# A change to a kernel

A Trainium2 kernel in raw Bass. Each change is traced through the code before it is run; then its result is given, and at the end why.

## The inputs

From the reference program:

~~~python
kernel_name = 'mk_decoder_postln_d1_seqx_r8_44c269'
~~~

The reference program's inputs, by name, type and shape:

~~~text
x: float32 [32, 64, 256]
ctx_512: float32 [32, 64, 64]
L0_attn_Wq: float32 [192, 256]
L0_attn_Wk: float32 [192, 256]
L0_attn_Wv: float32 [384, 256]
L0_attn_Wa: float32 [6, 256]
L0_attn_Wb: float32 [6, 256]
L0_attn_A_log: float32 [6]
L0_attn_dt_bias: float32 [6]
L0_attn_conv_q_w: float32 [192, 1, 4]
L0_attn_conv_k_w: float32 [192, 1, 4]
L0_attn_conv_v_w: float32 [384, 1, 4]
L0_attn_Wg: float32 [384, 256]
L0_attn_norm_w: float32 [64]
L0_attn_Wo: float32 [256, 384]
L0_xattn_q_norm_w: float32 [256]
L0_xattn_k_norm_w: float32 [64]
L0_xattn_w_out: float32 [256, 256]
L0_ffn_wa: float32 [256, 16]
L0_ffn_rg: float32 [16, 256, 128]
L0_ffn_rgb: float32 [16, 128]
L0_ffn_rw1: float32 [16, 256, 128]
L0_ffn_rb1: float32 [16, 128]
L0_ffn_rw2: float32 [16, 128, 256]
L0_ffn_rb2: float32 [16, 256]
L0_ffn_sg: float32 [2, 256, 128]
L0_ffn_sgb: float32 [2, 128]
L0_ffn_sw1: float32 [2, 256, 128]
L0_ffn_sb1: float32 [2, 128]
L0_ffn_sw2: float32 [2, 128, 256]
L0_ffn_sb2: float32 [2, 256]
~~~

## The kernel

This version passes the check below. Parts that the changes do not touch are left out, as marked.

~~~python
from contextlib import ExitStack
import numpy as np
import concourse.bass as bass
from concourse import mybir
F32 = mybir.dt.float32
BF16 = mybir.dt.bfloat16
U32 = mybir.dt.uint32
ALU = mybir.AluOpType
ACT = mybir.ActivationFunctionType
AXX = mybir.AxisListType.X
B, T, D = 32, 64, 256
NTOK = B * T
P = 128
NT = NTOK // P
KD = D // P
H, DK, DV = 6, 32, 64
HH = H // 2
KR = HH * DK
HV = H * DV
KSZ = 4
GT = 512
# ... lines 22 to 25 left out
ROWS = [KR] * 4 + [P] * 3
# ... lines 27 to 31 left out
E, SH, F = 16, 2, 128
# ... lines 33 to 37 left out
S_WEIGHT = D + 1
XG, XS, YO, GC, RB = 16, 8, 8, 2, 8
# ... lines 40 to 45 stand in the diff
C_ID = 0
C_LTRI = C_ID + P
# ... lines 48 to 51 left out
C_HM = C_HSEL + 32
# ... lines 53 to 100 left out
W_GB = W_NORM + 1
W_B1 = W_GB + NE
NCOL = W_B1 + NE
def at(count):
    return count + HEAD
def alone(eng):
    eng.nop(nofuse=True)
def over(ap, axis, n):
    ap = ap.unsqueeze(axis)
    shape = list(ap.shape)
    shape[axis] = n
    return ap.to_broadcast(shape)
def build(nc, xt_d, x_d, ctx_d, consts_d, row_d, col_d, wc_d, wg_d, wo_d, wout_d, wa_d, wexp_d, b1_d, b2_d, out_d):
    with ExitStack() as ctx:
# ... lines 115 to 121 left out
        def dma_sem(name):
            return ctx.enter_context(nc.semaphore(name))
# ... lines 124 to 130 left out
        inverse_dr = nc.dram_tensor("inverse_dr", [2, B, NB, BL, H * BL], F32, kind="Internal").ap()
# ... lines 132 to 134 left out
        idb = sb("idb", P, BF16)
        negb = sb("negb", 2 * T, BF16)
        xT = sb("xT", KD * NTOK)
        xn = sb("xn", NT * D)
        arena = sb("arena", 4 * NTOK)
# ... lines 140 to 158 left out
        work = sb("work", 12 * 1024)
        ident = consts[:, C_ID:C_ID + P]
        tmask = consts[:, C_TM:C_TM + T]
        ps = ctx.enter_context(nc.psum_tensor("ps", [P, 8, 512], F32))
        x3 = xn[:].rearrange("p (n d) -> p n d", d=D)
# ... lines 164 to 174 left out
        rq_tab = small[:, 7 * NT * H:7 * NT * H + NT]
        s_cst = dma_sem("weights_and_constants_in")
        s_wg = dma_sem("gate_weights_in")
# ... lines 178 to 184 stand in the diff
        s_att_in = [dma_sem(f"attention_in{b}") for b in range(2)]
        s_cpl_in = dma_sem("couplings_in")
        s_nn_in = dma_sem("inverses_in")
# ... lines 188 to 212 left out
        taps = colp[:, W_TAP:W_TAP + NCH * KSZ].rearrange("p (j k) -> p j k", k=KSZ)
# ... lines 214 to 221 stand in the diff
        s_dmm = counted("pe", "decay_sums_ready")
# ... lines 223 to 226 left out
        s_dg = counted("act", "diagonal_blocks_staged")
        rb_flat = xT[:, 0:H * BL * BL]
        rb = rb_flat.rearrange("p (i h t) -> p h i t", h=H, i=BL)
        nb_flat = xT[:, H * BL * BL:2 * H * BL * BL]
        nb = nb_flat.rearrange("p (i h t) -> p h i t", h=H, i=BL)
        nt_flat = arena[:, 4608:6144]
        tmp = arena[:, 7680:8064].rearrange("p (h n) -> p h n", h=H)
        s_inv = counted("dve", "inversion_step")
        zsel = consts[:, C_HM:C_HM + 2]
        qsel = consts[:, C_HM + 2:C_HM + 4]
        grouped = "p (m h c) -> p m h c"
        att = arena[:, 3072:6144].rearrange("p (u m h t) -> p u m h t", u=2, m=GP, h=H)
        cpl = work[:, 5120:6656].rearrange(grouped, m=GP, h=H)
# ... lines 240 to 247 stand in the diff
        xr = work[:, 10496:11008].rearrange("p (u c) -> p u c", u=2)
# ... lines 249 to 257 stand in the diff
        s_sgr = counted("pool", "gate_scaled")
        s_np = counted("pool", "upper_inverse_spread")
        s_mp = counted("pe", "merge_pe_step")
# ... lines 261 to 268 stand in the diff
            return at(LARGE_KEPT * g + step)
        def of_dve(g, step):
            return at(RIGHT_READY * g + step)
# ... lines 272 to 283 left out
        s_bn = counted("dve", "layernorm_stats_step")
        s_sd = counted("act", "layernorm_scale_step")
        s_rsd = counted("dve", "last_layernorm_scale_ready")
        s_x1 = counted("dve", "first_layernorm_done")
        s_rq = counted("dve", "query_square_mean_ready")
        kx = xT[:, 3072:4096].rearrange("p (u f y g r z c) -> p u f y g r z c", u=2, f=2, y=2, g=2, r=2, z=2)
        def key_block(n):
            flat = arena[:, n * 512:(n + 1) * 512] if n < 6 else work[:, (n - 6) * 512:(n - 5) * 512]
            return flat
# ... lines 293 to 329 left out
        s_ke = counted("act", "softmax_key_blocks_ready")
# ... lines 331 to 431 left out
        def _(sp):
# ... lines 433 to 443 left out
            sp.dma_start(x3, x_d.rearrange("(n p) d -> p n d", p=P)).then_inc(s_xn, 16)
# ... lines 445 to 448 left out
            for j in range(0, NSLOT, 2):
                sp.dma_start(slots_dr[j * P:(j + 2) * P].rearrange("(t p) d -> p t d", p=P), over(zero[:], 1, 2)
                             ).then_inc(s_zero_in, 16)
            sp.wait_ge(s_zero_in, 8 * NSLOT)
            sp.dma_start(slots_dr[:, S_DEST:S_DEST + 2].rearrange("(j p) c -> p j c", p=P).bitcast(U32),
# ... lines 454 to 467 stand in the diff
                                 ).then_inc(s_blk_in, 16)
            for n in range(NT):
                store_matrices(n)
                if 10 <= n < 10 + NB:
                    load_blocks(0, B // 2, [n - 10])
            load_blocks(B // 2, B, range(NB))
            def load_attention(g):
                if g >= 2:
                    sp.wait_ge(s_o, at(GP * (g - 1)))
                sp.dma_start(att[:, g % 2].rearrange("p m h t -> p m (h t)"),
                             mats_dr[GP * g:GP * (g + 1), :, 0:H * T].rearrange("n p c -> p n c")).then_inc(s_att_in[g % 2], 16)
            def load_couplings(g):
                if g >= 1:
                    sp.wait_ge(s_mp, of_pe(g - 1, LARGE_COUPLED))
                sp.dma_start(cpl.rearrange("p m h t -> p m (h t)"),
# ... lines 483 to 521 stand in the diff
            sp.dma_start(wab[:].rearrange("p (k e) -> p k e", k=KD),
# ... lines 523 to 553 left out
        def _(pe):
# ... lines 555 to 629 left out
            def sum_decays(n):
# ... lines 631 to 636 left out
                pe.matmul(ps[:, u, 0:H * T], idb[:], over(negb[:, 0:T], 1, H), start=False, stop=True).then_inc(s_dmm, 1)
            def multiply_keys(n):
# ... lines 639 to 641 left out
                for f in range(2):
                    for s in range(2):
                        c = n * P + 64 * s
                        for h in range(HH):
                            rows = slice(DK * h, DK * h + DK)
                            mm = pe.matmul(ps[64 * s:64 * s + 64, 2 + HH * u + h, 4 * T * f:4 * T * f + 2 * T],
                                           arena[rows, (2 + f) * NTOK + c:(2 + f) * NTOK + c + T], qk[rows, f, :, c:c + T],
# ... lines 649 to 659 left out
            def turn_keys(n):
                pe.wait_ge(s_kx, at(2 * n + 2))
                if n >= 2:
                    pe.wait_ge(s_ke, at(n - 1))
# ... lines 664 to 670 stand in the diff
                turn_keys(n)
# ... lines 672 to 681 stand in the diff
                    for h in range(H):
                        for r, rows in enumerate(quarters):
                            c = 32 * (r % 2)
                            mm = pe.matmul(ps[rows, 4, (m * H + h) * BL:(m * H + h + 1) * BL], cpl[rows, m, h, c:c + 32],
                                           lower_n[rows, m, h, 0:BL], start=True, stop=True)
                mm.then_inc(s_mp, 1)
            def correct_small(g):
# ... lines 689 to 706 stand in the diff
                for a in range(2):
                    for m in range(2):
# ... lines 709 to 735 stand in the diff
                for h in range(H):
                    for s in range(2):
                        r = slice(64 * s, 64 * s + 64)
                        mm = pe.matmul(ps[r, 0, h * DV:(h + 1) * DV], r64[r, g % 2, n % GP, h, :],
                                       vt[r, n * HV + h * DV:n * HV + (h + 1) * DV], start=True, stop=True)
                mm.then_inc(s_w0, 1)
            def attend(n):
                g = n // GP
# ... lines 744 to 747 left out
                for h in range(H):
                    for s in range(2):
                        r = slice(64 * s, 64 * s + 64)
                        mm = pe.matmul(ps[r, 1, h * DV:(h + 1) * DV], att[r, g % 2, n % GP, h, :],
# ... lines 752 to 760 left out
            def project(n):
                pe.wait_ge(s_ote, at(n + 1))
                if n >= 1:
                    pe.wait_ge(s_xr, at(n))
# ... lines 765 to 772 stand in the diff
                if i + 1 < NT:
                    solve(i + 1)
                if 2 <= i < NT + 2:
                    project(i - 2)
# ... lines 777 to 784 stand in the diff
                if n >= 1:
# ... lines 786 to 791 left out
            def score(n):
# ... lines 793 to 795 left out
                for r in range(4):
                    pe.matmul(ps[:, r, 0:4 * T], idb[:], over(causb, 1, 4), start=True, stop=False)
                for f in range(2):
                    for s in range(2):
                        q = slice(64 * s, 64 * s + 64)
                        for r in range(4):
                            rows = slice(32 * r, 32 * r + 32)
# ... lines 803 to 943 left out
            def next_experts(j):
                _, found = nc.values_load_multi_w_load_instructions(
# ... lines 946 to 973 left out
        def _(act):
# ... lines 975 to 983 left out
            def first_tap(g, j):
                act.wait_ge(s_proj, at(NCH * g + j + 1))
                act.wait_ge(s_silu, at(bank_free(j, g)))
                act.activation(ybuf[0:ROWS[j], BANK[j], :], ps[0:ROWS[j], BANK[j], :], ACT.Copy,
                               scale=taps[0:ROWS[j], j, KSZ - 1:KSZ]).then_inc(s_tap0, 1)
# ... lines 989 to 1000 left out
            def keep_values(g, j):
                act.wait_ge(s_vtr, at(3 * g + j + 1))
                act.activation(
                    vt[:, bass.ds(SPG * HV * g, SPG * HV)].rearrange("p (m c) -> p m c", m=SPG)[:, :, j * P:(j + 1) * P],
                    ps[:, 6, :].rearrange("p (m c) -> p m c", m=SPG), ACT.Copy).then_inc(s_vev, 1)
# ... lines 1006 to 1018 left out
            act.wait_ge(s_zero, at(2))
            act.wait_ge(s_kd, at(2))
            act.activation(rk, rk, ACT.Sqrt, bias=eps, scale=1.0 / CKV).then_inc(s_ka, 1)
# ... lines 1022 to 1042 left out
            act.activation(a_t, a_t, ACT.Exp, scale=-1.0).then_inc(s_gk, 1)
            act.activation(b_t, ab3[:, :, H:2 * H], ACT.Exp, scale=-1.0).then_inc(s_gk, 1)
            act.activation(rowp[:, R_ALOG:R_ALOG + H], rowp[:, R_ALOG:R_ALOG + H], ACT.Exp).then_inc(s_gk, 1)
            act.wait_ge(s_gk, at(1))
            act.activation(a_t, a_t, ACT.Ln, bias=1.0).then_inc(s_gk, 1)
            act.wait_ge(s_gd, at(5))
            act.activation(nk3, n23[:, :, H:2 * H], ACT.Ln).then_inc(s_gk, 1)
            act.activation(rq3, n23[:, :, 0:H], ACT.Ln, scale=float(DK)).then_inc(s_gk, 1)
            act.wait_ge(s_gk, at(6))
            act.activation(tab(T_NK), tab(T_NK), ACT.Exp, scale=0.5).then_inc(s_gk, 1)
            act.activation(tab(T_RQ), tab(T_RQ), ACT.Exp, scale=-0.5).then_inc(s_gk, 1)
            def decay_factors(n):
                act.wait_ge(s_dmm, at(n + 1))
                if n >= 2:
                    act.wait_ge(s_mat, at(n - 1))
# ... lines 1058 to 1067 stand in the diff
                    decay_factors(n + 1)
                stage_diagonal(n)
            act.wait_ge(s_zero, at(3))
            act.wait_ge(s_mat, at(NT))
            act.wait_ge(s_kp, at(16))
            def spread_keys(n):
                if n >= 2:
                    act.wait_ge(s_kt, at(n - 1))
                heads = krope[:, n * CKV:(n + 1) * CKV].rearrange("p (f g c) -> p f g c", f=2, g=2)
                for z in range(2):
# ... lines 1078 to 1092 stand in the diff
                if g >= 2:
                    act.wait_ge(s_w0, at(GP * (g - 1)))
                act.activation(r64[:, g % 2, :, :, 0:32], upper_n, ACT.Copy, scale=qsel[:, 0:1]).then_inc(s_ma, 1)
# ... lines 1096 to 1103 stand in the diff
            def square_heads(n):
                act.wait_ge(s_og, at(n + 1))
# ... lines 1106 to 1108 left out
            def head_scales(n):
                act.wait_ge(s_ms, at(n + 1))
                act.activation(ms[:, n % 2, :], ms[:, n % 2, :], ACT.Ln, bias=eps, scale=1.0 / DV).then_inc(s_rms, 1)
# ... lines 1112 to 1114 left out
                act.activation(rs[:, n % 2, :], ms[:, n % 2, :], ACT.Exp, scale=-0.5).then_inc(s_rms, 1)
            def keep_heads(n):
                act.wait_ge(s_ot, at(n + 1))
                if n >= 2:
                    act.wait_ge(s_xo, at(n - 1))
# ... lines 1120 to 1133 stand in the diff
                if 0 <= i < NT:
                    square_heads(i)
# ... lines 1136 to 1141 left out
                g, k = divmod(i + 5, GP)
                if g < NGP and k == 0:
                    keep_small(g)
                if g < NGP and k == 1:
# ... lines 1146 to 1151 stand in the diff
                    act.wait_ge(s_sc, at(n - 1))
                act.activation(qT[:, n % 2].rearrange("p f n -> p (f n)"), turned_in[:, 0:D], ACT.Copy).then_inc(s_qe, 1)
            def exponentials(n):
                act.wait_ge(s_sub, at(n + 1))
                row = prob[:, n % 2].rearrange("p r h k -> p (r h k)")
                act.activation(row, row, ACT.Exp, scale=rq_tab[:, n:n + 1]).then_inc(s_exp, 1)
            def keep_exponentials(n):
                for f in range(2):
# ... lines 1160 to 1162 left out
                    act.activation(probT[:, n % 2, f, :], ps[:, 5, :], ACT.Copy).then_inc(s_pte, 1)
            def invert_sums(n):
# ... lines 1165 to 1167 left out
                act.activation(rsum[:, n % 2, :], attended[:, D:2 * D], ACT.Ln).then_inc(s_ln, 1)
                act.wait_ge(s_ln, at(n + 1))
                act.activation(rsum[:, n % 2, :], rsum[:, n % 2, :], ACT.Exp, scale=-1.0).then_inc(s_rr2, 1)
            def second_scale(n):
# ... lines 1172 to 1174 left out
                act.activation(rs2[:, n % 2, :], mv2[:, n % 2, 1:2], ACT.Ln, bias=eps).then_inc(s_r2, 1)
                act.wait_ge(s_r2, at(2 * n + 1))
                act.activation(rs2[:, n % 2, :], rs2[:, n % 2, :], ACT.Exp, scale=-0.5).then_inc(s_r2, 1)
            def keep_tokens(n):
                act.wait_ge(s_x2t, at(n + 1))
# ... lines 1180 to 1186 stand in the diff
            act.wait_ge(s_rqa, at(2))
            for i in range(NT + 3):
# ... lines 1189 to 1201 left out
            act.activation(elog_flat, logits, ACT.Exp, scale=-1.0).then_inc(s_el, 1)
            def keep_weights(g):
                act.wait_ge(s_lgt, at(g + 1))
                act.activation(combT[:, g * GT:(g + 1) * GT], ps[:, 4 + g, :], ACT.Copy).then_inc(s_lt, 1)
            def stage_rows(m):
                act.activation(xst[:, 4 * m:4 * m + 4, :, 0:D], over(x3[:, 4 * m:4 * m + 4, :], 2, 2), ACT.Copy).then_inc(s_xst, 1)
# ... lines 1208 to 1210 left out
            for g in range(NG):
                for e in range(SH):
# ... lines 1213 to 1216 left out
                    act.activation(hbuf[:, e, :], ps[:, e, :], ACT.Gelu,
                                   bias=colp[:, E + e + W_GB:E + e + W_GB + 1]).then_inc(s_ge, 1)
# ... lines 1219 to 1223 left out
            def keep_rows(j):
                act.wait_ge(s_xgt, at(j + 1))
                act.wait_ge(s_hh, at(j - 1))
                act.activation(xgT[:, j % 2].rearrange("p k n -> p (k n)"), ps[:, j % 2, 0:D], ACT.Copy).then_inc(s_xge, 1)
# ... lines 1228 to 1231 left out
            def keep_products(j):
                act.wait_ge(s_yt, at(j + 1))
                act.wait_ge(s_yo, at(j - 1))
                act.activation(yTb[:, j % 2, :], ps[:, 4 + j % 2, 0:P], ACT.Copy).then_inc(s_yte, 1)
# ... lines 1236 to 1248 left out
            def last_rows(c):
                act.wait_ge(s_nb, at(c + 1))
                for t in range(GC):
                    n = GC * c + t
                    act.activation(ob[:, n, :], x3[:, n, :], ACT.Identity, scale=ri3[:, c, t:t + 1],
                                   bias=nb3[:, c, t:t + 1]).then_inc(s_ob, 1)
# ... lines 1255 to 1260 left out
        def _(dve):
# ... lines 1262 to 1292 left out
            dve.memset(eps, 1e-5).then_inc(s_zero, 1)
            dve.memset(eps16, HD * 1e-5).then_inc(s_zero, 1)
# ... lines 1295 to 1300 left out
            dve.tensor_tensor(ctx3, ctx3, over(rk, 2, CKV), ALU.mult).then_inc(s_kd, 1)
# ... lines 1302 to 1310 left out
            dve.tensor_tensor(g_t, ab3[:, :, 0:H], over(rowp[:, R_DT:R_DT + H], 1, NT), ALU.add).then_inc(s_gd, 1)
# ... lines 1312 to 1322 left out
            dve.scalar_tensor_tensor(g_t, g_t, -1.0, over(rowp[:, R_ALOG:R_ALOG + H], 1, NT),
# ... lines 1324 to 1326 left out
            dve.reciprocal(c_t, c_t).then_inc(s_gd, 1)
# ... lines 1328 to 1344 stand in the diff
            dve.wait_ge(s_kmm, at(NT))
            dve.memset(nb_flat, 0.0).then_inc(s_inv, 1)
            dve.wait_ge(s_inv, at(1))
# ... lines 1348 to 1353 stand in the diff
                prod = tmp[:, :, 0:t * w].rearrange("p h (i c) -> p h i c", i=t)
                dve.wait_ge(s_inv, at(2 + 2 * k))
                dve.tensor_tensor(prod, over(rb[:, :, 0:t, t], 3, w), over(nb[:, :, t, t:BL], 2, t), ALU.mult).then_inc(s_inv, 1)
                dve.wait_ge(s_inv, at(3 + 2 * k))
                dve.tensor_tensor(nb[:, :, 0:t, t:BL], nb[:, :, 0:t, t:BL], prod, ALU.subtract).then_inc(s_inv, 1)
# ... lines 1359 to 1390 stand in the diff
                part = sg[:, n * HV:(n + 1) * HV]
                dve.tensor_tensor(part, ps[:, 1, 0:HV], part, ALU.mult).then_inc(s_og, 1)
# ... lines 1393 to 1398 left out
            def add_residual(n):
# ... lines 1400 to 1402 left out
                dve.tensor_tensor(xr[:, n % 2, :], ps[:, 3, 0:D], x3[:, n, :], ALU.add).then_inc(s_xr, 1)
            def row_moments(n):
# ... lines 1405 to 1423 stand in the diff
                if 2 <= i < NT + 2:
# ... lines 1425 to 1431 left out
                g, k = divmod(i + 5, GP)
# ... lines 1433 to 1441 stand in the diff
                dve.wait_ge(s_mx, at(n + 1))
                if n >= 2:
                    dve.wait_ge(s_pt, at(2 * (n - 1)))
                dve.tensor_tensor(prob[:, n % 2], scores, over(mxs[:, n % 2], 3, T), ALU.subtract).then_inc(s_sub, 1)
# ... lines 1446 to 1451 left out
            def add_softmax(n):
                dve.wait_ge(s_xp, at(n + 1))
                row = x3[:, n, :]
# ... lines 1455 to 1460 left out
                dve.bn_aggr(mv2[:, n % 2, :], bn2[:, n % 2, :]).then_inc(s_bn2, 1)
            def second_norm(n):
                dve.wait_ge(s_r2, at(2 * n + 2))
                row = x3[:, n, :]
                dve.tensor_scalar(row, row, mv2[:, n % 2, 0:1], rs2[:, n % 2, :], ALU.subtract, ALU.mult).then_inc(s_x2, 1)
# ... lines 1466 to 1549 left out
            def next_biases(j):
                _, found = nc.values_load_multi_w_load_instructions(
# ... lines 1552 to 1612 left out
        def _(pool):
# ... lines 1614 to 1617 left out
            def square_channels(g):
                for j in range(4):
                    pool.wait_ge(s_silu, at(NCH * g + j + 1))
                    pool.wait_ge(s_ss, at(g))
                    src = arena[0:KR, bass.ds(g * GT + j * NTOK, GT)]
# ... lines 1623 to 1659 left out
            for n in range(NT):
                if n >= 2:
                    pool.wait_ge(s_dmm, at(n - 1))
                pool.tensor_tensor(gst[:, n % 2], over(small[:, n * H + T_G * NT * H:n * H + T_G * NT * H + H], 2, T),
                                   over(tmask, 1, H), ALU.mult).then_inc(s_gst, 1)
# ... lines 1665 to 1667 left out
            def scale_values(n):
                part = vt[:, n * HV:(n + 1) * HV].rearrange("p (h t) -> p h t", h=H)
                pool.tensor_tensor(part, part, over(small[:, n * H + T_NK * NT * H:n * H + T_NK * NT * H + H], 2, DV),
                                   ALU.mult).then_inc(s_vs, 1)
            def scale_gate(n):
                part = sg[:, n * HV:(n + 1) * HV].rearrange("p (h t) -> p h t", h=H)
                pool.tensor_tensor(part, part, over(small[:, n * H + T_RQ * NT * H:n * H + T_RQ * NT * H + H], 2, DV),
                                   ALU.mult).then_inc(s_sgr, 1)
            def norm_heads(n):
                pool.wait_ge(s_rms, at(2 * n + 2))
                part = sg[:, n * HV:(n + 1) * HV].rearrange("p (h t) -> p h t", h=H)
                pool.tensor_tensor(part, part, over(rs[:, n % 2, :], 2, DV), ALU.mult).then_inc(s_og2, 1)
            def spread_upper(g):
                pool.wait_ge(s_nn_in, 32 * (g + 1))
                if g >= 1:
                    pool.wait_ge(s_ma, of_act(g - 1, LEFT_READY))
                    pool.wait_ge(s_md, of_dve(g - 1, RIGHT_READY))
                pool.tensor_tensor(upper_n.rearrange("p m h (z c) -> p (m h) z c", z=2),
                                   over(nn[:, 0].rearrange("p m h c -> p (m h) c"), 2, 2),
                                   over(over(zsel, 1, GP * H), 3, BL), ALU.mult).then_inc(s_np, 1)
            for n in range(NT // 2):
                scale_values(n)
            pool.wait_ge(s_inv, at(2 * BL))
# ... lines 1691 to 1694 left out
            scale_gate(0)
# ... lines 1696 to 1705 stand in the diff
            def rotate_queries(n):
# ... lines 1707 to 1709 left out
                row = x3[:, n, :]
# ... lines 1711 to 1717 left out
            def block_values(n):
                if n >= 2:
                    pool.wait_ge(s_pv, at(n - 1))
                pool.tensor_tensor(vblk[:, n % 2].rearrange("p s g (z c) -> p (s g) z c", z=2),
                                   over(vdup[:, n].rearrange("p s (g c) -> p (s g) c", g=NKV), 2, 2),
# ... lines 1723 to 1738 left out
            pool.tensor_tensor(comb[:, :, 0:E], pick, over(best[:, 5], 2, E), ALU.mult).then_inc(s_cmb, 1)
            pool.tensor_tensor(comb2, pick2, over(best[:, 6], 2, E), ALU.mult).then_inc(s_cmb, 1)
# ... lines 1741 to 1801 left out
~~~

## The check

Each version is built for the chip and then run in the instruction-level simulator with its race detector on. The run must end, and the outputs must be finite and agree with the reference within bounds. A version can fail by a data race, a semaphore race, a deadlock, NaN or inf, wrong values, a read of memory that it has not written, or a refusal by the build. The simulator fills memory that was never written with NaN and refuses most reads of bytes that still belong to an earlier tile.

## Change 1, to the kernel above

~~~diff
--- before.py
+++ after.py
@@ -40,6 +40,7 @@
 BL = 16
 NB = T // BL
 GP = 4
+ST = 4
 NGP = NT // GP
 HEAD = 16
 NEG = -1e30
@@ -178,7 +179,7 @@
         s_wo = dma_sem("out_weights_in")
         s_xt = [dma_sem(f"xt_in{g}") for g in range(NG)]
         s_xn = dma_sem("x_and_context_in")
-        s_mat_out = [dma_sem(f"matrices_and_blocks_out{u}") for u in range(2)]
+        s_mat_out = [dma_sem(f"matrices_and_blocks_out{u}") for u in range(ST)]
         s_blk_in = dma_sem("blocks_in")
         s_inv_out = [dma_sem(f"inverse_out{k}") for k in range(2)]
         s_out = [dma_sem(f"out_done{u}") for u in range(2)]
@@ -214,8 +215,8 @@
         def bank_free(j, g):
             return NCH * g + (j - 4 if j >= 4 else min(j + 4, 6 if j < 3 else 3) - NCH if j < 3 else 3 - NCH) + 1
         qk = arena[:].rearrange("p (w f n) -> p f w n", w=2, f=2)
-        mats = work[:, 5120:6656].rearrange("p (u w h t) -> p u w h t", u=2, w=2, h=H)
-        diag = work[:, 6656:7424].rearrange("p (u k c) -> p u k c", u=2, k=NB)
+        mats = work[:, 0:3072].rearrange("p (u w h t) -> p u w h t", u=ST, w=2, h=H)
+        diag = work[:, 3072:4608].rearrange("p (u k c) -> p u k c", u=ST, k=NB)
         gst = work[:, 7424:8192].rearrange("p (u h t) -> p u h t", u=2, h=H)
         est = work[:, 8192:8960].rearrange("p (u h t) -> p u h t", u=2, h=H)
         s_gst = counted("pool", "decays_spread")
@@ -240,8 +241,8 @@
         nn = work[:, 7424:8192].rearrange("p (f m h c) -> p f m h c", f=2, m=GP, h=H)
         lower_n = work[:, 8192:8960].rearrange(grouped, m=GP, h=H)
         upper_n = xT[:, 3072:3840].rearrange(grouped, m=GP, h=H)
-        cs = work[:, 6656:7424].rearrange(grouped, m=GP, h=H)
-        cl = arena[:, 6144:7680].rearrange(grouped, m=GP, h=H)
+        cs = work[:, 6656:7040].rearrange(grouped, m=GP, h=H)
+        cl = arena[:, 6144:6912].rearrange(grouped, m=GP, h=H)
         r64 = xT[:, 0:3072].rearrange("p (u m h c) -> p u m h c", u=2, m=GP, h=H)
         osq = work[:, 8960:9728].rearrange("p (u c) -> p u c", u=2)
         ogT = work[:, 9728:10496].rearrange("p (u k n) -> p u k n", u=2, k=3)
@@ -249,9 +250,9 @@
         ms = work[:, 11352:11364].rearrange("p (u c) -> p u c", u=2)
         rs = work[:, 11364:11376].rearrange("p (u c) -> p u c", u=2)
         bn = work[:, 11376:11388].rearrange("p (u c) -> p u c", u=2)
-        mv = work[:, 11388:11392].rearrange("p (u c) -> p u c", u=2)
+        mv = work[:, 11008:11040].rearrange("p (n c) -> p n c", n=NT)
         sd = work[:, 11392:11394].rearrange("p (u c) -> p u c", u=2)
-        rsd = work[:, 11394:11396].rearrange("p (u c) -> p u c", u=2)
+        rsd = work[:, 11040:11056]
         eps = work[:, 11396:11397]
         s_zero = counted("dve", "constants_and_padding_ready")
         s_vs = counted("pool", "values_scaled")
@@ -261,8 +262,8 @@
         s_ma = counted("act", "merge_act_step")
         s_md = counted("dve", "merge_dve_step")
         SMALL_COUPLED, SMALL_CORRECTED, LARGE_COUPLED, LARGE_CORRECTED = 1, 2, 4, 6
-        SMALL_KEPT, LEFT_READY, LARGE_KEPT = 1, 2, 4
-        LOWER_SPREAD, LOWER_READY, UPPER_READY, RIGHT_READY = 2, 3, 4, 6
+        LOWER_SPREAD, SMALL_KEPT, LEFT_READY, LARGE_KEPT = 2, 3, 4, 6
+        LOWER_READY, UPPER_READY, RIGHT_READY = 1, 2, 4
         def of_pe(g, step):
             return at(LARGE_CORRECTED * g + step)
         def of_act(g, step):
@@ -454,14 +455,14 @@
                          spare_i[:].rearrange("p (j c) -> p j c", c=2)).then_inc(s_zero_in, 16)
             columns = blocks_dr.rearrange("n (s k i) (g c) -> k g (n s) i c", s=2, k=NB, g=NB)
             def store_matrices(n):
-                u = n % 2
+                u = n % ST
                 sp.wait_ge(s_mat, at(n + 1))
                 sp.dma_start(mats_dr[n], mats[:, u].rearrange("p w h t -> p (w h t)")).then_inc(s_mat_out[u], 16)
                 sp.wait_ge(s_dg, at(n + 1))
                 sp.dma_start(blocks_dr[n], diag[:, u].rearrange("p k c -> p (k c)")).then_inc(s_mat_out[u], 16)
             def load_blocks(b0, b1, some):
-                for u in range(2):
-                    sp.wait_ge(s_mat_out[u], 32 * (b1 // 4))
+                for u in range(ST):
+                    sp.wait_ge(s_mat_out[u], 32 * (b1 // (2 * ST)))
                 for k in some:
                     p0 = B * k
                     sp.dma_start(rb_flat[p0 + b0:p0 + b1].rearrange("p (i c) -> p i c", i=BL), columns[k, k, b0:b1]
@@ -483,39 +484,35 @@
                              mats_dr[GP * g:GP * (g + 1), :, H * T:].rearrange("n p c -> p n c")).then_inc(s_cpl_in, 16)
             def load_inverses(g):
                 if g >= 1:
-                    sp.wait_ge(s_md, of_dve(g - 1, LOWER_SPREAD))
+                    sp.wait_ge(s_ma, of_act(g - 1, LOWER_SPREAD))
                     sp.wait_ge(s_np, at(g))
                 for f in (1, 0):
                     sp.dma_start(nn[:, f].rearrange("p m h c -> p m (h c)"),
                                  inverse_dr[f, 2 * GP * g:2 * GP * (g + 1)].rearrange("(n s) k i c -> (s k i) n c", s=2)
                                  ).then_inc(s_nn_in, 16)
-            for u in range(2):
-                sp.wait_ge(s_mat_out[u], 32 * (NT // 2))
             load_couplings(0)
             load_attention(0)
             for z in range(2):
                 sp.dma_start(vdup[64 * z:64 * z + 64].rearrange("p n s c -> p (n s) c"),
                              ctx_d.rearrange("(b k) c -> k b c", c=CKV, k=T)).then_inc(s_vin, 16)
             def store_inverses(f, k, src):
+                b0, b1 = ((0, 2 * GP), (2 * GP, B))[k]
                 for j in range(NB):
-                    b0 = k * B // 2
-                    sp.dma_start(inverse_dr[f, b0:b0 + B // 2, j].rearrange("b i c -> b (i c)"),
-                                 src[B * j + b0:B * j + b0 + B // 2]).then_inc(s_inv_out[k], 16)
+                    sp.dma_start(inverse_dr[f, b0:b1, j].rearrange("b i c -> b (i c)"),
+                                 src[B * j + b0:B * j + b1]).then_inc(s_inv_out[k], 16)
             sp.wait_ge(s_inv, at(2 * BL))
             store_inverses(0, 0, nb_flat)
             sp.wait_ge(s_inv, at(2 * BL + 1))
             store_inverses(1, 0, nt_flat)
+            sp.wait_ge(s_inv_out[0], 16 * 2 * NB)
+            load_inverses(0)
             for f, src in enumerate((nb_flat, nt_flat)):
                 store_inverses(f, 1, src)
-            sp.wait_ge(s_inv_out[0], 16 * 2 * NB)
-            load_inverses(0)
             sp.wait_ge(s_inv_out[1], 16 * 2 * NB)
-            load_attention(1)
             for g in range(1, NGP):
                 load_inverses(g)
                 load_couplings(g)
-                if g + 1 < NGP:
-                    load_attention(g + 1)
+                load_attention(g)
             sp.wait_ge(s_ot, at(NT))
             sp.wait_ge(s_xr, at(NT))
             sp.dma_start(wsh, wexp_d[E:NE].rearrange("e p c -> p e c")).then_inc(s_rw, 16)
@@ -664,7 +661,7 @@
                 for f in range(2):
                     for y in range(2):
                         c = 2 * P * f + P * y
-                        mm = pe.transpose(ps[:, 6 + n % 2, c:c + P],
+                        mm = pe.transpose(ps[:, n % 2, c:c + P],
                                           kx[:, n % 2, f, y].rearrange("p g r z c -> p (g r z c)"), ident)
                 mm.then_inc(s_kt, 1)
             for n in range(NT):
@@ -672,10 +669,13 @@
             pe.wait_ge(s_ke, at(NT))
             pe.wait_ge(s_pw, at(1))
             pe.wait_ge(s_zero, at(4))
+            def keep_clock(k):
+                for _ in range(k):
+                    pe.matmul(ps[:, 3, D:2 * D], idb[:], over(negb[:, 0:T], 1, 4), start=True, stop=True)
             quarters = [slice(32 * r, 32 * r + 32) for r in range(4)]
             def couple_small(g):
                 pe.wait_ge(s_cpl_in, 16 * (g + 1))
-                pe.wait_ge(s_md, of_dve(g, LOWER_SPREAD))
+                pe.wait_ge(s_ma, of_act(g, LOWER_SPREAD))
                 if g >= 1:
                     pe.wait_ge(s_ma, of_act(g - 1, LARGE_KEPT))
                 for m in range(GP):
@@ -689,18 +689,19 @@
                 pe.wait_ge(s_ma, of_act(g, SMALL_KEPT))
                 pe.wait_ge(s_np, at(g + 1))
                 if g >= 1:
-                    pe.wait_ge(s_md, of_dve(g - 1, RIGHT_READY))
+                    pe.wait_ge(s_md, of_dve(g - 1, UPPER_READY))
                 for m in range(GP):
                     for h in range(H):
                         for r in (0, 2):
                             rows = quarters[r]
-                            pe.matmul(ps[rows, 6, (m * H + h) * BL:(m * H + h + 1) * BL], upper_n[rows, m, h, :],
-                                      cs[rows, m, h, 0:BL], start=True, stop=True)
+                            pe.matmul(ps[rows, 4, (m * H + h) * BL:(m * H + h + 1) * BL], upper_n[rows, m, h, :],
+                                      cs[rows, m, h, :], start=True, stop=True)
+                keep_clock(4)
                 for m in range(GP):
                     for h in range(H):
-                        for rows in quarters:
-                            mm = pe.matmul(ps[rows, 5, (m * H + h) * BL:(m * H + h + 1) * BL], cs[rows, m, h, :],
-                                           upper_n[rows, m, h, BL:2 * BL], start=True, stop=True)
+                        for r, rows in enumerate(quarters):
+                            mm = pe.matmul(ps[32 * r:32 * r + BL, 5, (m * H + h) * BL:(m * H + h + 1) * BL],
+                                           cs[rows, m, h, :], upper_n[rows, m, h, BL:2 * BL], start=True, stop=True)
                 mm.then_inc(s_mp, 1)
             def couple_large(g):
                 pe.wait_ge(s_md, of_dve(g, LOWER_READY))
@@ -709,27 +710,31 @@
                         for h in range(H):
                             for s in range(2):
                                 rows = quarters[2 * s]
-                                mm = pe.matmul(ps[64 * s:64 * s + 64, 4 + 3 * a, (m * H + h) * 32:(m * H + h + 1) * 32],
-                                               cpl[rows, 2 * a + m, h, :], lower_n[rows, 2 * a + m, h, :],
+                                mm = pe.matmul(ps[quarters[2 * s + 1], 7 - 3 * a, (m * H + h) * 32:(m * H + h + 1) * 32],
+                                               cpl[rows, 2 * a + m, h, 32:64], lower_n[rows, 2 * a + m, h, :],
                                                start=True, stop=True)
                     mm.then_inc(s_mp, 1)
-            def correct_large(g):
+                    keep_clock(2)
+            def correct_large(g, a):
                 pe.wait_ge(s_md, of_dve(g, UPPER_READY))
-                for a in range(2):
-                    pe.wait_ge(s_ma, of_act(g, LARGE_KEPT - 1 + a))
-                    for m in range(2):
-                        for h in range(H):
-                            for s in range(2):
-                                rows = quarters[2 * s + 1]
-                                mm = pe.matmul(ps[64 * s:64 * s + 64, 5 + a, (m * H + h) * 32:(m * H + h + 1) * 32],
-                                               cl[rows, 2 * a + m, h, :], upper_n[rows, 2 * a + m, h, :],
-                                               start=True, stop=True)
-                    mm.then_inc(s_mp, 1)
-            merge = [couple_small, correct_small, couple_large, correct_large]
+                pe.wait_ge(s_ma, of_act(g, LARGE_KEPT - 1 + a))
+                if a == 1:
+                    pe.wait_ge(s_md, of_dve(g, RIGHT_READY - 1))
+                elif g >= 1:
+                    pe.wait_ge(s_md, of_dve(g - 1, RIGHT_READY))
+                keep_clock(2)
+                for m in range(2):
+                    for h in range(H):
+                        for s in range(2):
+                            rows = quarters[2 * s + 1]
+                            mm = pe.matmul(ps[quarters[2 * s], 6, (m * H + h) * 32:(m * H + h + 1) * 32],
+                                           cl[rows, 2 * a + m, h, :], upper_n[rows, 2 * a + m, h, :],
+                                           start=True, stop=True)
+                mm.then_inc(s_mp, 1)
             def solve(n):
                 g = n // GP
                 pe.wait_ge(s_ma, of_act(g, LEFT_READY))
-                pe.wait_ge(s_md, of_dve(g, RIGHT_READY))
+                pe.wait_ge(s_md, of_dve(g, RIGHT_READY - 1 + n % GP // 2))
                 pe.wait_ge(s_vs, at(n + 1))
                 if n >= 1:
                     pe.wait_ge(s_w, at(n))
@@ -765,8 +770,15 @@
                 for k in range(3):
                     mm = pe.matmul(ps[:, 3, 0:D], ogT[:, n % 2, k, :], wo3[:, k, :], start=(k == 0), stop=(k == 2))
                 mm.then_inc(s_xo, 1)
-            for work_of in merge:
-                work_of(0)
+            pe.wait_ge(s_inv, at(2 * BL))
+            keep_clock(60)
+            couple_small(0)
+            keep_clock(8)
+            correct_small(0)
+            keep_clock(8)
+            couple_large(0)
+            keep_clock(8)
+            correct_large(0, 0)
             for i in range(-1, NT + 2):
                 if 0 <= i < NT:
                     attend(i)
@@ -777,8 +789,16 @@
                 if 1 <= i < NT + 1:
                     turn_heads(i - 1)
                 g, k = divmod(i + 5, GP)
-                if g < NGP:
-                    merge[k](g)
+                if k == 0 and g <= NGP:
+                    correct_large(g - 1, 1)
+                if k == 0 and g < NGP:
+                    couple_small(g)
+                if k == 1 and g < NGP:
+                    correct_small(g)
+                if k == 2 and g < NGP:
+                    couple_large(g)
+                if k == 3 and g < NGP:
+                    correct_large(g, 0)
             pe.wait_ge(s_xr, at(NT))
             def turn_queries(n):
                 pe.wait_ge(s_qr, at(4 * n + 4))
@@ -1058,10 +1078,10 @@
                 act.activation(est[:, n % 2].rearrange("p h t -> p (h t)"), ps[:, n % 2, 0:H * T], ACT.Exp).then_inc(s_e, 1)
             def stage_diagonal(n):
                 act.wait_ge(s_mat, at(n + 1))
-                if n >= 2:
-                    act.wait_ge(s_mat_out[n % 2], 32 * (n // 2))
-                act.activation(diag[:, n % 2].rearrange("p k (h t) -> p h k t", h=H),
-                               mats[:, n % 2, 1].rearrange("p h (k t) -> p h k t", k=NB), ACT.Copy).then_inc(s_dg, 1)
+                if n >= ST:
+                    act.wait_ge(s_mat_out[n % ST], 32 * (n // ST))
+                act.activation(diag[:, n % ST].rearrange("p k (h t) -> p h k t", h=H),
+                               mats[:, n % ST, 1].rearrange("p h (k t) -> p h k t", k=NB), ACT.Copy).then_inc(s_dg, 1)
             decay_factors(0)
             for n in range(NT):
                 if n + 1 < NT:
@@ -1078,15 +1098,25 @@
                     act.activation(kx[:, n % 2, :, z, :, :, z, :], over(heads, 3, 2), ACT.Copy).then_inc(s_kx, 1)
             def keep_key_block(n):
                 act.wait_ge(s_kt, at(n + 1))
-                act.activation(key_block(n), ps[:, 6 + n % 2, :], ACT.Copy).then_inc(s_ke, 1)
+                if n == 6:
+                    for u in range(ST):
+                        act.wait_ge(s_mat_out[u], 32 * (NT // ST))
+                act.activation(key_block(n), ps[:, n % 2, :], ACT.Copy).then_inc(s_ke, 1)
             spread_keys(0)
             for n in range(NT):
                 if n + 1 < NT:
                     spread_keys(n + 1)
                 keep_key_block(n)
+            def spread_lower(g):
+                act.wait_ge(s_nn_in, 32 * (g + 1))
+                if g >= 1:
+                    act.wait_ge(s_mp, of_pe(g - 1, LARGE_COUPLED))
+                for z in range(2):
+                    act.activation(lower_n[:, :, :, BL * z:BL * (z + 1)], nn[:, 1], ACT.Copy,
+                                   scale=zsel[:, z:z + 1]).then_inc(s_ma, 1)
             def keep_small(g):
                 act.wait_ge(s_mp, of_pe(g, SMALL_COUPLED))
-                act.activation(cs[:, :, :, 0:BL], ps[:, 4, 0:GP * H * BL].rearrange(grouped, m=GP, h=H), ACT.Copy,
+                act.activation(cs, ps[:, 4, 0:GP * H * BL].rearrange(grouped, m=GP, h=H), ACT.Copy,
                                scale=zsel[:, 1:2]).then_inc(s_ma, 1)
             def first_columns(g):
                 act.wait_ge(s_md, of_dve(g, UPPER_READY))
@@ -1096,8 +1126,8 @@
             def keep_large(g):
                 for a in range(2):
                     act.wait_ge(s_mp, of_pe(g, LARGE_COUPLED - 1 + a))
-                    act.activation(cl[:, 2 * a:2 * a + 2, :, 0:32],
-                                   ps[:, 4 + 3 * a, 0:2 * H * 32].rearrange(grouped, m=2, h=H), ACT.Copy).then_inc(s_ma, 1)
+                    act.activation(cl[:, 2 * a:2 * a + 2],
+                                   ps[:, 7 - 3 * a, 0:2 * H * 32].rearrange(grouped, m=2, h=H), ACT.Copy).then_inc(s_ma, 1)
             def keep_solution(n):
                 act.wait_ge(s_w0, at(n + 1))
                 act.activation(vt[:, n * HV:(n + 1) * HV], ps[:, 0, 0:HV], ACT.Copy).then_inc(s_w, 1)
@@ -1120,14 +1150,14 @@
                 act.activation(ogT[:, n % 2].rearrange("p k n -> p (k n)"), ps[:, 2, 0:3 * P], ACT.Copy).then_inc(s_ote, 1)
             def row_scales(n):
                 act.wait_ge(s_bn, at(2 * n + 2))
-                if n >= 2:
-                    act.wait_ge(s_rq, at(n - 1))
-                act.activation(sd[:, n % 2, :], mv[:, n % 2, 1:2], ACT.Ln, bias=eps).then_inc(s_sd, 1)
+                act.activation(sd[:, n % 2, :], mv[:, n, 1:2], ACT.Ln, bias=eps).then_inc(s_sd, 1)
                 act.wait_ge(s_sd, at(2 * n + 1))
-                act.activation(rsd[:, n % 2, :], sd[:, n % 2, :], ACT.Exp, scale=-0.5).then_inc(s_sd, 1)
+                act.activation(rsd[:, n:n + 1], sd[:, n % 2, :], ACT.Exp, scale=-0.5).then_inc(s_sd, 1)
+            spread_lower(0)
             keep_small(0)
             first_columns(0)
             keep_large(0)
+            spread_lower(1)
             for i in range(-1, NT + 2):
                 if i + 1 < NT:
                     keep_solution(i + 1)
@@ -1146,6 +1176,8 @@
                     first_columns(g)
                 if g < NGP and k == 2:
                     keep_large(g)
+                if g + 1 < NGP and k == 3:
+                    spread_lower(g + 1)
             def keep_queries(n):
                 act.wait_ge(s_qt, at(n + 1))
                 if n >= 2:
@@ -1180,7 +1212,7 @@
                 act.activation(x2T3[:, :, n * P:(n + 1) * P], turned_in[:, D:2 * D].rearrange("p (k n) -> p k n", k=KD),
                                ACT.Copy).then_inc(s_x2e, 1)
             keep_queries(0)
-            act.wait_ge(s_rq, at(NT))
+            act.wait_ge(s_rq, at(2))
             act.activation(rq_tab, rq_tab, ACT.Ln, bias=eps16, scale=float(HD)).then_inc(s_rqa, 1)
             act.wait_ge(s_rqa, at(1))
             act.activation(rq_tab, rq_tab, ACT.Exp, scale=-0.5).then_inc(s_rqa, 1)
@@ -1328,17 +1360,17 @@
             dve.wait_ge(s_gd, at(9))
             dve.memset(xT[:, 3072:4096], 0.0).then_inc(s_zero, 1)
             def matrices(n):
-                u = n % 2
+                u, v = n % 2, n % ST
                 dve.wait_ge(s_e, at(n + 1))
                 dve.tensor_tensor(est[:, u], est[:, u],
                                   over(small[:, n * H + T_C * NT * H:n * H + T_C * NT * H + H], 2, T), ALU.mult).then_inc(s_ec, 1)
                 dve.wait_ge(s_ec, at(n + 1))
                 dve.wait_ge(s_kmm, at(n + 1))
-                if n >= 2:
-                    dve.wait_ge(s_mat_out[u], 32 * (n // 2))
-                    dve.wait_ge(s_dg, at(n - 1))
+                if n >= ST:
+                    dve.wait_ge(s_mat_out[v], 32 * (n // ST))
+                    dve.wait_ge(s_dg, at(n - ST + 1))
                 prod = ps[:, 2 + HH * u:2 + HH * (u + 1), :].rearrange("p k (f c) -> p (k f) c", f=2)
-                dve.tensor_tensor(mats[:, u], prod[:, :, 0:2 * T].rearrange("p h (w t) -> p w h t", w=2),
+                dve.tensor_tensor(mats[:, v], prod[:, :, 0:2 * T].rearrange("p h (w t) -> p w h t", w=2),
                                   over(est[:, u], 1, 2), ALU.mult).then_inc(s_mat, 1)
             for n in range(NT):
                 matrices(n)
@@ -1348,6 +1380,7 @@
             for h in range(H):
                 ins = dve.memset(nb_flat[:, h * BL:h * BL + (H * BL + 1) * (BL - 1) + 1:H * BL + 1], 1.0)
             ins.then_inc(s_inv, 1)
+            dve.memset(ps[:, 5:7, :], 0.0).then_inc(s_zero, 1)
             dve.wait_ge(s_blk_in, 2 * 16 * NB)
             for k, t in enumerate(range(BL - 1, 0, -1)):
                 w = BL - t
@@ -1359,32 +1392,22 @@
             dve.wait_ge(s_inv, at(2 * BL))
             dve.tensor_copy(nt_flat.rearrange("p (t h i) -> p h t i", t=BL, h=H),
                             nb_flat.rearrange("p (i h t) -> p h t i", i=BL, h=H)).then_inc(s_inv, 1)
-            dve.memset(work[:, 6656:7424], 0.0)
-            dve.memset(arena[:, 6144:7680], 0.0).then_inc(s_zero, 1)
             dve.wait_ge(s_xn, 32)
-            def spread_lower(g):
-                dve.wait_ge(s_nn_in, 32 * (g + 1))
-                if g >= 1:
-                    dve.wait_ge(s_mp, of_pe(g - 1, LARGE_COUPLED))
-                for z in range(2):
-                    dve.tensor_scalar(lower_n[:, :, :, BL * z:BL * (z + 1)], nn[:, 1], zsel[:, z:z + 1], None,
-                                      ALU.mult).then_inc(s_md, 1)
             def correct_inverses(g):
                 dve.wait_ge(s_mp, of_pe(g, SMALL_CORRECTED))
                 part = lower_n[:, :, :, 0:BL]
-                dve.tensor_tensor(part, part, ps[:, 6, 0:GP * H * BL].rearrange(grouped, m=GP, h=H),
+                dve.tensor_tensor(part, part, ps[:, 4, 0:GP * H * BL].rearrange(grouped, m=GP, h=H),
                                   ALU.subtract).then_inc(s_md, 1)
                 part = upper_n[:, :, :, BL:2 * BL]
                 dve.tensor_tensor(part, part, ps[:, 5, 0:GP * H * BL].rearrange(grouped, m=GP, h=H),
                                   ALU.subtract).then_inc(s_md, 1)
-            def last_columns(g):
+            def last_columns(g, a):
                 if g >= 2:
                     dve.wait_ge(s_w0, at(GP * (g - 1)))
-                for a in range(2):
-                    dve.wait_ge(s_mp, of_pe(g, LARGE_CORRECTED - 1 + a))
-                    dve.scalar_tensor_tensor(r64[:, g % 2, 2 * a:2 * a + 2, :, 32:64], upper_n[:, 2 * a:2 * a + 2],
-                                             qsel[:, 1:2], ps[:, 5 + a, 0:2 * H * 32].rearrange(grouped, m=2, h=H),
-                                             ALU.mult, ALU.subtract).then_inc(s_md, 1)
+                dve.wait_ge(s_mp, of_pe(g, LARGE_CORRECTED - 1 + a))
+                dve.scalar_tensor_tensor(r64[:, g % 2, 2 * a:2 * a + 2, :, 32:64], upper_n[:, 2 * a:2 * a + 2],
+                                         qsel[:, 1:2], ps[:, 6, 0:2 * H * 32].rearrange(grouped, m=2, h=H),
+                                         ALU.mult, ALU.subtract).then_inc(s_md, 1)
             def gate_values(n):
                 dve.wait_ge(s_sgr, at(n + 1))
                 dve.wait_ge(s_o, at(n + 1))
@@ -1405,19 +1428,13 @@
                 dve.wait_ge(s_xr, at(n + 1))
                 dve.bn_stats(bn[:, n % 2, :], xr[:, n % 2, :]).then_inc(s_bn, 1)
                 dve.wait_ge(s_bn, at(2 * n + 1))
-                if n >= 2:
-                    dve.wait_ge(s_rq, at(n - 1))
-                dve.bn_aggr(mv[:, n % 2, :], bn[:, n % 2, :]).then_inc(s_bn, 1)
+                dve.bn_aggr(mv[:, n, :], bn[:, n % 2, :]).then_inc(s_bn, 1)
             def norm_rows(n):
                 dve.wait_ge(s_sd, at(2 * n + 2))
-                dve.tensor_scalar(x3[:, n, :], xr[:, n % 2, :], mv[:, n % 2, 0:1], rsd[:, n % 2, :],
+                dve.tensor_scalar(x3[:, n, :], xr[:, n % 2, :], mv[:, n, 0:1], rsd[:, n:n + 1],
                                   ALU.subtract, ALU.mult).then_inc(s_x1, 1)
-                dve.scalar_tensor_tensor(rq_tab[:, n:n + 1], mv[:, n % 2, 1:2], rsd[:, n % 2, :], rsd[:, n % 2, :],
-                                         ALU.mult, ALU.mult).then_inc(s_rq, 1)
-            spread_lower(0)
             correct_inverses(0)
-            last_columns(0)
-            spread_lower(1)
+            last_columns(0, 0)
             for i in range(-1, NT + 3):
                 if 0 <= i < NT:
                     gate_values(i)
@@ -1433,9 +1450,12 @@
                 if g < NGP and k == 1:
                     correct_inverses(g)
                 if g < NGP and k == 3:
-                    last_columns(g)
-                    if g + 1 < NGP:
-                        spread_lower(g + 1)
+                    last_columns(g, 0)
+                if g <= NGP and k == 0:
+                    last_columns(g - 1, 1)
+            dve.tensor_tensor(rq_tab, mv[:, :, 1], rsd, ALU.mult).then_inc(s_rq, 1)
+            dve.wait_ge(s_rq, at(1))
+            dve.tensor_tensor(rq_tab, rq_tab, rsd, ALU.mult).then_inc(s_rq, 1)
             def shift_scores(n):
                 dve.wait_ge(s_sc, at(n + 1))
                 dve.tensor_reduce(mxs[:, n % 2], scores, AXX, ALU.max).then_inc(s_mx, 1)
@@ -1696,10 +1716,10 @@
             scale_gate(1)
             for i in range(-1, NT):
                 g, k = divmod(i + 5, GP)
+                if i >= 0:
+                    norm_heads(i)
                 if g < NGP and k == 0:
                     spread_upper(g)
-                if i >= 0:
-                    norm_heads(i)
                 if 2 <= i + 2 < NT:
                     scale_gate(i + 2)
             pool.wait_ge(s_kp, at(16))
~~~

### Trace

1. The hunks, in order.
- `ST = 4`, and `s_mat_out` grows to four semaphores.
- `mats` moves to `work[0:3072]`, `diag` to `work[3072:4608]`, four slots each.
- `cs` shrinks to 16 columns, `cl` to 32.
- `mv` and `rsd` get one slot per tile, in `work[11008:11056]`.
- The `s_ma` and `s_md` step numbers change.
- SP: new slot counts, one wait removed, inverse stores split 0:8 and 8:32, loads reordered.
- PE: `turn_keys` goes to banks 0/1. New `keep_clock` writes `ps[:, 3, D:2 * D]`. The merge uses banks 4, 5, 7/4 and 6, and `correct_large` is split by `a`.
- ACT: takes over `spread_lower`, waits at key block 6, drops an `s_rq` wait.
- DVE: zeroes banks 5 and 6, drops the `cs`/`cl` memsets, forms `rq_tab` after the loop.
- Pool: `norm_heads` comes before `spread_upper`.

2. Staging slots. `mats` needs 4·2·6·64 = 3072 elements and `diag` 4·4·96 = 1536; both match.
- `load_blocks(0, 16)` waits for 32·(16//8) = 64 per semaphore, which is tiles 0 to 7.
- Can the store of tile 8 fill that count? It follows `s_mat` at(9), and `matrices(8)` already waited for `s_mat_out[0]` ≥ 64, so it cannot.
- `load_blocks(16, 32)` waits for 128, all stores, which replaces the removed wait before `load_couplings(0)`.
- Key blocks 6 to 15 cover `work[0:5120]`; the wait for 128 at `n == 6` guards them.
- Earlier users of `work[0:4608]`, and any other users of `work[11008:11056]`, are in lines left out.

3. Banks 0/1 for `turn_keys`. The last readers are `decay_factors(14)` and `(15)`. ACT waits for `s_mat` at(NT) before `spread_keys`, and `matrices(15)` waited for `s_e` at(16). PE reaches these banks through `s_kx`. `solve` writes bank 0 after `s_ke` at(NT).

4. `dve.memset(ps[:, 5:7, :], 0.0)`. It follows `s_kmm` at(NT) and DVE's own wait on `s_inv` at(1), placed behind `matrices(15)`. It is an fp32 write, legal for VectorE. It replaces the removed memset as increment 4 of `s_zero`, which PE waits for.

5. Counts. ACT per group: spread 1 and 2, small 3, left 4, large 5 and 6; the order `spread_lower(0)`, small, first, large, `spread_lower(1)` fits. PE: 1, 2, 3, 4, then `correct_large(0, 0)` is 5. At i = -1 (g = 1, k = 0) `correct_large(0, 1)` is 6, ahead of `couple_small(1)`. The last is `correct_large(3, 1)` at i = 11. DVE: 1, 2, then `last_columns` 3 and 4. `solve(0)` needs step 3, issued before the loop. `solve(6)` at i = 5 needs step 4 of group 1, issued at i = 3. The constants agree with all three streams.

6. Merge values.
- Bank 5: `correct_small` writes partitions 32r to 32r+15. The rest stay zero from step 4, as the zero half of `cs` gave before.
- Bank 6: quarters 0 and 2 are written; 1 and 3 stay zero, as the zero half of `cl` gave.
- Bank 4: `correct_inverses` subtracts leftover `couple_small` results in quarters 1 and 3 of `lower_n`. `couple_large` reads only `quarters[2 * s]`, and `spread_lower` rewrites the buffer next group.
- `cl` rows in quarters 1 and 3 come from `cpl[..., 32:64]`, the rows `correct_large` reads. Quarters 0 and 2 of bank 7 hold earlier key products, written memory.
- Clearing by `start=True` touches bits only, so the zeros survive.

7. Merge reuse. Bank 4 passes through `SMALL_KEPT`, `LOWER_READY` and `LARGE_KEPT`. Bank 5 waits for `UPPER_READY` of g-1. Bank 6 waits for `RIGHT_READY - 1` or `RIGHT_READY` of g-1. `lower_n` waits for `LARGE_COUPLED` of g-1. `upper_n` waits for `RIGHT_READY`, now after the `a = 1` read. Each reuse has its wait.

8. Inverses. `load_inverses(0)` reads batches 0:8 after 8 stores, 128. `load_attention(1)` overwrites `nt_flat` (arena 4608:6144) after `s_inv_out[1]` ≥ 128. `r64[:, 1]` overlaps `nb_flat`, and group 1 starts only behind `load_inverses(1)`, after that same wait.

9. Pool order, a cycle? At i = 3 `spread_upper(2)` now sits behind `norm_heads(3)`. PE at i = 4 runs `turn_heads(3)` before `correct_small(2)`, the consumer of `s_np` on PE. The waits of `turn_heads` are left out; if it takes the normed heads, no new dependency arises for PE.

10. Removed `s_rq` waits. `mv` and `rsd` are no longer reused. `sd[n % 2]` is guarded by `s_sd` at(2n-1) in the trip before, which includes the Exp of n-2. The final products follow `norm_rows(15)` and its wait on `s_sd` at(32), and give two increments for `s_rq` at(2).

11. `keep_clock` and bank 3. It writes columns 256:512 on all 128 partitions. `project` writes `ps[:, 3, 0:D]`, and `add_residual` reads it: `dve.tensor_tensor(xr[:, n % 2, :], ps[:, 3, 0:D], ...)`, incrementing `s_xr`. The calls before the loop follow `s_inv` at(32), so they come after all `matrices` reads. Are the calls in the loop kept apart from `add_residual`?
- i = 2: PE issues `project(0)`, `turn_heads(1)`, `correct_large(1, 0)`. The last waits for `UPPER_READY` of group 1 (DVE trip 0), `s_ma` step 5 of group 1 (ACT trip 1) and `RIGHT_READY` of group 0 (DVE trip -1). Then `keep_clock(2)` runs.
- `add_residual(0)` cannot read before `project(0)` ends, so it comes later than all of those. The first printed PE wait on `s_xr` at(1) is in `project(1)`, at i = 3.
- i = 4: `project(2)`, then `keep_clock(4)` inside `correct_small(2)`, again with no `s_xr` wait. The pattern lasts to i = 11.
- The waits of `add_residual` and `turn_heads` are left out. They come from the passing version, which had no filler matmul to order against.

The Trainium skill, page "PSUM — Partial Sum Buffer", states that two engines on one bank and quadrant collide even at disjoint columns, and that PSUM must be guarded by bank. So a TensorE write and a VectorE read of bank 3 have no printed line ordering them, from i = 2 on.

12. Weighing. The counts, values and buffer reuse close on printed lines. The open fault is step 11, a missing order that exists on every schedule and is first met at i = 2. The bytes are disjoint, so outputs would not show it in a byte-level model; how finely the simulator tracks banks, the Trainium skill does not say. The new homes of `mats`, `diag` and `mv` remain a smaller unverified risk. The forecast is a bank conflict on bank 3 between `keep_clock` and `add_residual`.

Verdict before the run: it fails with a data race (chance of passing: 36 in 100).

### Result

The version failed with a data race.

~~~text
PsumBankConflict: PSUM bank conflict (core 0): DVE READ(ps) and the earlier PE WRITE(ps) both use PSUM bank 3, partitions 0-31, and nothing orders them: the earlier instruction is PE instruction #1279 and engine DVE is only synchronized with PE instructions through #1274.
Prior Instruction I-2034 :  PE Matmult out=[dt.float32@ps_set+1792:[[4096, 128], [1, 256]]] in=[dt.bfloat16@negb_set:[[128, 128], [0, 4], [1, 64]], dt.bfloat16@idb_set:[[128, 128], [1, 128]]] start_tensor_calc=True stop_tensor_calc=True tile_size=(128, 128) tile_position=(0, 0) 
Current Instruction I-8662 : DVE TensorTensor wait:S[delta_output_ready]>=17 out=[dt.float32@work_set+10496:[[12288, 128], [1, 256]]] in=[dt.float32@ps_set+1536:[[4096, 128], [1, 256]], dt.float32@xn_set:[[4096, 128], [1, 256]]] op=AluOpType.add  update:S[residual_added]++1
~~~

## Trying a fix

Step 11 found it. `ps_set+1792` is bank 3, column 256, the `keep_clock` output of PE #1279; `ps_set+1536` is `ps[:, 3, 0:D]`, read by `add_residual(0)`. Its wait, `delta_output_ready` at 17, is at(1), and orders PE only through #1274. Every in-loop filler from i = 2 needs the preceding `s_xr` count.

~~~diff
--- before.py
+++ after.py
@@ -790,4 +790,6 @@
                     turn_heads(i - 1)
                 g, k = divmod(i + 5, GP)
+                if 2 <= i <= NT - 5:
+                    pe.wait_ge(s_xr, at(i - 1))
                 if k == 0 and g <= NGP:
                     correct_large(g - 1, 1)
~~~

At trip i the last reader of bank 3 is `add_residual(i - 2)`, whose increment makes at(i - 1), so all fillers through i = 11 follow it. `project(i - 1)` already waits for that count, so the wait only moves earlier. A cycle would need that read to depend on PE work that stands between the new wait and the one in `project(i - 1)`, the merge step of trip i among it, which no printed line shows. The left-out DVE order is one risk; a hidden fault in the new staging homes or in unwritten columns of bank 7 is the other. Chance of passing: 76 in 100.

The patched version passed the check.

The run confirms that a wait on `s_xr` orders the loop's fillers behind `add_residual` and closes no cycle; it was not run on a chip. This cures the fault. In trips that run `correct_small` or `couple_large`, the wait also precedes matmuls on other banks that come before the first filler, so it gives up their overlap with that read; a wait just before the first filler of such a trip would be narrower. In trips that start with `correct_large`, the filler comes before the matmuls anyway. The forecast's doubt about the left-out DVE order did not trip the run.

## Why change 1 failed

The deciding rule is in the Trainium skill, page "PSUM — Partial Sum Buffer": two engines on one bank and quadrant collide even at disjoint columns, so the order has to be kept by bank and quadrant; the filler writes all four quadrants of bank 3. Before the change, the printed loop wrote bank 3 on TensorE in `project` alone. Its increment of `s_xo` released the read, and its wait on `s_xr` held the next write back. On a chip (not run) an overlap would raise a collision error and could give the reader wrong data, by the same skill page.

The trace in hindsight. Step 11 decided it and holds: it named the unordered pair on bank 3 and the trip where it is first met. Its clause that the read comes later than all three signals is not shown by the printed lines for the `s_ma` step; what the fault needs is only that none of them follows the read. One clause of step 6 overreaches: the printed key products fill only columns 0:128 and 256:384 of bank 7, while `keep_large` reads 0:384, so columns 128:256 of quarters 0 and 2 rest on left-out lines. The patched version reads the same columns and passed. The result settles step 12's doubt: between two engines in PSUM, the checker orders accesses by bank and partitions, not bytes. It also shows the wait of `add_residual`, which step 11 had marked as left out; it is the increment of `project(0)`. Steps 2, 6, 9 and 11 rested partly on left-out lines. The patched version leaves the new homes of `mats`, `diag`, `mv` and the Pool order unchanged, so those doubts did not trip the simulator.

To carry over. When filler matmuls are added to keep TensorE busy, list every VectorE or ScalarE access to the target bank in the quadrants that the filler writes, whatever the columns, and check that each filler lies after the wait that frees the bank and before the increment its next reader waits for.
